# A change to a kernel

A Trainium2 kernel in Tile for eight cores. Each change is traced through the code before it is run; then its result is given, and at the end why.

## The inputs

From the reference program:

~~~python
kernel_name = 'mk_conv_seq_d2_conv_nchw1024_r2_ce673d'
~~~

The reference program's inputs, by name, type and shape, before any split over the cores:

~~~text
x: bfloat16 [32, 512, 14, 14]
L0_conv_w1: bfloat16 [128, 512, 1, 1]
L0_conv_b1: bfloat16 [128]
L0_conv_g1: bfloat16 [128]
L0_conv_be1: bfloat16 [128]
L0_conv_w2: bfloat16 [128, 128, 3, 3]
L0_conv_b2: bfloat16 [128]
L0_conv_g2: bfloat16 [128]
L0_conv_be2: bfloat16 [128]
L0_conv_w3: bfloat16 [512, 128, 1, 1]
L0_conv_b3: bfloat16 [512]
L0_conv_g3: bfloat16 [512]
L0_conv_be3: bfloat16 [512]
L0_conv_residual_scale: bfloat16 [1]
L1_conv_w1: bfloat16 [128, 512, 1, 1]
L1_conv_w2: bfloat16 [128, 128, 3, 3]
L1_conv_w3: bfloat16 [512, 128, 1, 1]
L1_conv_bias1b: bfloat16 [1]
L1_conv_bias2a: bfloat16 [1]
L1_conv_bias2b: bfloat16 [1]
L1_conv_bias3a: bfloat16 [1]
L1_conv_bias3b: bfloat16 [1]
L1_conv_rscale: bfloat16 [1]
L1_conv_rbias: bfloat16 [1]
~~~

## The kernel

This version passes the check below.

~~~python
from contextlib import ExitStack
import numpy as np
import concourse.bass as bass
import concourse.tile as tile
from concourse import mybir
from concourse.libnrt import (
    PhysicalAddress,
    get_dma_mask_from_physical,
    logical_to_physical_core_id,
)
BF = mybir.dt.bfloat16
F32 = mybir.dt.float32
ACTF = mybir.ActivationFunctionType
ALU = mybir.AluOpType
AX = mybir.AxisListType
ET = mybir.EngineType
N_CORES = 8
IMGS = 4
HW = 196
NJ = 4
NPIX = 32 * HW
EPS = 1e-5
def input_shard_spec():
    return {"x": (("core_a", "core_b", "hbm"), None, None, None)}
def kernel(tc, ins, outs):
    nc = tc.nc
    out = outs[0]
    x = ins["x"]
    GROUPS = [list(range(N_CORES))]
    const = np.zeros((97, 8), np.float32)
    for r in range(96):
        c = r % 12
        if c < 3 or c in (7, 10):
            const[r, 0] = (1.0 if c < 3 else 98.0) / NPIX
            const[r, 1] = -const[r, 0]
        else:
            const[r, 2] = 1.0 / NPIX
    const[96, 2] = 1.0
    const[:32, 3] = 1.0 / NPIX
    for r in range(64):
        const[r, 4 + (0, 1, 2, 0, 1, 3, 2, 3)[r % 8]] = 1.0 / NPIX
    const[64, 4:8] = 1.0
    const_dram = nc.inline_tensor(const)
    with ExitStack() as ctx:
        sb = ctx.enter_context(tc.sbuf_pool(name="sb", bufs=1))
        ps = ctx.enter_context(tc.psum_pool(name="ps", bufs=1))
        def bank(i, name, shape=(128, 512), dt=F32):
            return ps.tile(list(shape), dt, tag=f"b{i}", bufs=1, name=name)
        xs = [sb.tile([128, NJ, HW], BF, name=f"x{n}") for n in range(IMGS)]
        wl1 = sb.tile([128, 2176], BF, name="wl1")
        w1n = [sb.tile([128, 512], BF, name="w1n0")[:], wl1[:, 0:512]]
        w2n = [sb.tile([128, 1152], BF, name="w2n0")[:], wl1[:, 512:1664]]
        w3n = [sb.tile([128, 512], BF, name="w3n0")[:], wl1[:, 1664:2176]]
        cst = sb.tile([97, 8], F32, name="cst")
        identf = sb.tile([128, 128], F32, name="identf")
        identb = sb.tile([128, 128], BF, name="identb")
        gb = sb.tile([128, 12], BF, name="gb")
        gf = sb.tile([128, 12], F32, name="gf")
        obl = sb.tile([128, 3], BF, name="obl")
        bw = sb.tile([2, 3, 128], BF, name="bw")
        bsc = sb.tile([2, 3], BF, name="bsc")
        one2 = sb.tile([2, HW], BF, name="one2")
        rb2 = sb.tile([2, HW], BF, name="rb2")
        rsc = sb.tile([128, 1], BF, name="rsc")
        junk = sb.tile([128, 512], BF, name="junk")
        pace = sb.tile([128, 128], BF, name="pace")
        junkv = sb.tile([128, 512], BF, name="junkv")
        recv = [sb.tile([97, 128], F32, name=f"recv{k}") for k in range(2)]
        recvm = sb.tile([32, 128], F32, name="recvm")
        recvq = sb.tile([65, 128], F32, name="recvq")
        slots = sb.tile([128, 28, NJ, HW], BF, name="slots")
        def col(name):
            return ins[name].rearrange("(p o) -> p o", o=1)
        def load_x(eng, n, j0=0, j1=NJ):
            eng.dma_start(
                out=xs[n][:, j0:j1, :],
                in_=x[n].rearrange("(p j) h w -> p j (h w)", p=128)[:, j0:j1, :],
            )
        def load_w(eng, l, which):
            if which == 3:
                eng.dma_start(
                    out=w3n[l],
                    in_=ins[f"L{l}_conv_w3"].rearrange("(p j) i h w -> p (j i h w)", j=NJ),
                )
            else:
                t = (w1n if which == 1 else w2n)[l]
                eng.dma_start(
                    out=t, in_=ins[f"L{l}_conv_w{which}"].rearrange("o i h w -> o (i h w)")
                )
        for t in recv:
            nc.vector.memset(t[:], EPS)
        nc.vector.memset(recvq[:], EPS)
        nc.gpsimd.memset(identb[:], 1.0)
        nc.gpsimd.memset(identf[:], 1.0)
        nc.gpsimd.affine_select(
            out=identf[:], in_=identf[:], compare_op=ALU.is_equal, fill=0.0, base=0,
            pattern=[[-1, 128]], channel_multiplier=1,
        )
        nc.gpsimd.affine_select(
            out=identb[:], in_=identb[:], compare_op=ALU.is_equal, fill=0.0, base=0,
            pattern=[[-1, 128]], channel_multiplier=1,
        )
        load_w(nc.sync, 0, 1)
        load_x(nc.scalar, 0, 0, 2)
        load_x(nc.scalar, 0, 2, 4)
        nc.sync.dma_start(out=rsc[:], in_=col("L0_conv_residual_scale").to_broadcast([128, 1]))
        load_x(nc.sync, 1)
        load_x(nc.scalar, 2)
        load_x(nc.sync, 3, 0, 2)
        load_x(nc.sync, 3, 2, 4)
        nc.gpsimd.dma_start(out=cst[:], in_=const_dram[:, :])
        load_w(nc.sync, 0, 2)
        load_w(nc.sync, 0, 3)
        for c, nm in enumerate(["L0_conv_g1", "L0_conv_be1", "L0_conv_g2", "L0_conv_be2"]):
            nc.sync.dma_start(out=gb[:, c : c + 1], in_=col(nm))
        for c, nm in enumerate(["L0_conv_g3", "L0_conv_be3"]):
            nc.sync.dma_start(
                out=gb[:, 4 + 4 * c : 8 + 4 * c], in_=ins[nm].rearrange("(p j) -> p j", j=NJ)
            )
        BIAS = [["bias1b", "bias2b", "bias3b"], ["bias2a", "bias3a", "rbias"]]
        for i in range(2):
            for k in range(3):
                nc.sync.dma_start(
                    out=bsc[i : i + 1, k : k + 1], in_=col(f"L1_conv_{BIAS[i][k]}")
                )
        for k, nm in enumerate(("rscale", "bias3b", "rbias")):
            nc.sync.dma_start(
                out=obl[:, k : k + 1], in_=col(f"L1_conv_{nm}").to_broadcast([128, 1])
            )
        a1 = [sb.tile([128, 14, 14], BF, name=f"a1_{n}") for n in range(IMGS)]
        c1s = [sb.tile([128, 14, 14], BF, name=f"c1s{n}") for n in range(IMGS)]
        w1t = [sb.tile([128, NJ, 128], BF, name=f"w1t{l}") for l in range(2)]
        w2t = [sb.tile([128, 9, 128], BF, name=f"w2t{l}") for l in range(2)]
        w3t = [sb.tile([128, NJ, 128], BF, name=f"w3t{l}") for l in range(2)]
        obf = sb.tile([128, 3], F32, name="obf")
        rsf = obf[:, 0:1]
        sp = sb.tile([128, 2], F32, name="sp")
        g3 = sb.tile([128, 8], F32, name="g3")
        tiny = sb.tile([128, 2], F32, name="tiny")
        w1v = [w1n[l].rearrange("o (p j) -> o j p", j=NJ) for l in range(2)]
        w2v = [w2n[l].rearrange("o (i t) -> o t i", t=9) for l in range(2)]
        w3v = [w3n[l].rearrange("p (j i) -> p j i", j=NJ) for l in range(2)]
        with tc.collective(
            replica_groups=GROUPS,
            shared_outs=[
                recv[0][0:96, :], recv[1][0:96, :], recvm[:], recvq[0:64, :], slots[:],
            ],
            sems=4 + 7,
        ) as cc, tc.manual_schedule(engines={ET.PE, ET.Activation, ET.DVE, ET.Pool}):
            nc.vector.memset(junk[:], 0.0)
            zer = sb.tile([128, HW], BF, name="zer")
            nc.gpsimd.memset(zer[:], 0.0)
            nc.vector.memset(tiny[:], 1.0)
            nc.scalar.preload_act_table_set("natural_log_exp_and_others")
            def warm(p, k):
                for _ in range(k):
                    nc.tensor.matmul(
                        p[:, :], lhsT=junk[:, :128], rhs=junk[:], start=True, stop=True
                    )
            def transp(b, views, dst, engs):
                pt = bank(b, f"tr{nc.next_id()}", (128, 8, 128), BF)
                for i, v in enumerate(views):
                    nc.tensor.transpose(pt[:, i, :], v, identb[:])
                nb = len(views)
                if engs == "v":
                    nc.vector.tensor_copy(dst, pt[:, :nb, :])
                else:
                    nc.scalar.copy(dst, pt[:, :nb, :])
            def exchange(k, rows_ps, rsb, dst, eng="v"):
                if eng == "v":
                    nc.vector.tensor_copy(rsb[:], rows_ps)
                else:
                    nc.scalar.copy(rsb[:], rows_ps)
                inc = cc.remote_dma_broadcast_einops(
                    dst, rsb[:], remote_sem=cc.sems[k], repeat="R p c -> S (R p) c"
                )
                return inc
            def exchange_cols(k, st, tt, nr, dst):
                nc.vector.transpose(tt[:], st[:])
                inc = 0
                for b in range(4):
                    q = slice(32 * b, 32 * b + 32)
                    inc += cc.remote_dma_broadcast_einops(
                        dst[:, q], tt[32 * b : 32 * b + nr, :], remote_sem=cc.sems[k],
                        repeat="R c f -> S (R c) f",
                    )
                    trig[k].append(cc.last_trigger)
                return inc
            trig = {0: [], 1: [], 3: []}
            def arrived(k, *insts):
                for t in trig[k]:
                    for i in insts:
                        tc.declare_no_dep(
                            i.ins, t.ins, reason="own slot counted by the arrival semaphore"
                        )
            def bn_params(k, inc, gcol, bcol, red, wb):
                wt = cc.wait_inc(cc.sems[k], inc, acquire=[recv[k][0:96, :]])
                mm = nc.tensor.matmul(
                    red[:, 0:3], lhsT=recv[k][:], rhs=cst[:, 0:3], start=True, stop=True
                )
                arrived(k, wt, mm)
                warm(wb, 4)
                pr = sb.tile([128, 8], F32, name=f"pr{k}")
                nv, nmg, r, s, b = (pr[:, i : i + 1] for i in range(5))
                nc.vector.tensor_scalar(
                    out=nv, in0=red[:, 0:1], scalar1=red[:, 0:1], scalar2=red[:, 2:3],
                    op0=ALU.mult, op1=ALU.subtract,
                )
                nc.scalar.activation(r, nv, ACTF.Abs_reciprocal_sqrt)
                nc.vector.tensor_tensor(out=nmg, in0=red[:, 1:2], in1=gcol, op=ALU.mult)
                nc.vector.tensor_tensor(out=s, in0=r, in1=gcol, op=ALU.mult)
                nc.vector.scalar_tensor_tensor(
                    out=b, in0=r, scalar=nmg, in1=bcol, op0=ALU.mult, op1=ALU.add
                )
                return s, b
            TAPS = [4, 0, 1, 2, 3, 5, 6, 7, 8]
            def conv3x3(p, wt, src, first=True):
                pv = p[:, :HW].rearrange("p (h w) -> p h w", h=14)
                for i, t in enumerate(TAPS):
                    dy, dx = t // 3 - 1, t % 3 - 1
                    ya, yb, xa, xe = max(0, -dy), 14 - max(0, dy), max(0, -dx), 14 - max(0, dx)
                    nc.tensor.matmul(
                        pv[:, ya:yb, xa:xe], lhsT=wt[:, t, :],
                        rhs=src[:, ya + dy : yb + dy, xa + dx : xe + dx],
                        start=first and i == 0, stop=i == 8,
                    )
            def stats(p, st, n):
                if n == 3:
                    v = st[:, 6:12].rearrange("p (h s) -> p h s", s=3)
                    nc.vector.bn_stats(out=v, in_=p[:, :HW])
                    nc.vector.scalar_tensor_tensor(
                        out=v[:, :, 0], in0=v[:, :, 1], scalar=98.0, in1=v[:, :, 1],
                        op0=ALU.mult, op1=ALU.mult,
                    )
                    return
                nc.vector.reduce_sum(out=st[:, n : n + 1], in_=p[:, :HW], axis=AX.X)
                nc.scalar.activation(
                    junkv[:, :HW], p[:, :HW], ACTF.Square, accum_out=st[:, 3 + n : 4 + n]
                )
            y1 = [bank(n, f"y1_{n}") for n in range(IMGS)]
            warm(y1[3], 4)
            for b, j0, j1 in ((6, 0, 1), (5, 1, 2), (4, 2, 4)):
                transp(b, [w1v[0][:, j, :] for j in range(j0, j1)], w1t[0][:, j0:j1, :], "v")
            nc.scalar.activation(sp[:, 0:1], rsc[:], ACTF.Abs)
            nc.scalar.activation(sp[:, 0:1], sp[:, 0:1], ACTF.Exp, scale=-1.0)
            nc.scalar.activation(sp[:, 0:1], sp[:, 0:1], ACTF.Ln, bias=1.0)
            st1 = sb.tile([128, 32], F32, name="st1")
            st2 = sb.tile([128, 32], F32, name="st2")
            qc = sb.tile([128, 32], F32, name="qc")
            tt = [sb.tile([128, 32], F32, name=f"tt{k}") for k in range(3)]
            for t in (st1, st2, qc):
                nc.gpsimd.memset(t[:], 0.0)
            nc.gpsimd.tensor_scalar(
                out=sp[:, 1:2], in0=rsc[:], scalar1=0.0, scalar2=sp[:, 0:1],
                op0=ALU.max, op1=ALU.add,
            )
            for n in (0, 1, 2, 3):
                for j in range(NJ):
                    nc.tensor.matmul(
                        y1[n][:, :HW], lhsT=w1t[0][:, j, :], rhs=xs[n][:, j, :],
                        start=j == 0, stop=j == NJ - 1,
                    )
                stats(y1[n], st1, n)
            inc = exchange_cols(0, st1, tt[0], 12, recv[0][0:96, :])
            nc.scalar.preload_act_table_set("abs_reciprocal_sqrt_and_small")
            tr = bank(6, "trw2a", (128, 8, 128), BF)
            tr2 = bank(5, "trw2b", (128, 8, 128), BF)
            for t in range(5):
                nc.tensor.transpose(tr[:, t, :], w2v[0][:, t, :], identb[:])
            for t in range(5, 9):
                nc.tensor.transpose(tr2[:, t - 5, :], w2v[0][:, t, :], identb[:])
            nc.vector.tensor_copy(w2t[0][:, 0:5, :], tr[:, 0:5, :])
            nc.vector.tensor_copy(w2t[0][:, 5:9, :], tr2[:, 0:4, :])
            tr3 = bank(4, "trw3", (128, 8, 128), BF)
            for j in range(NJ):
                nc.tensor.transpose(tr3[:, j, :], w3v[0][:, j, :], identb[:])
            nc.gpsimd.tensor_copy(gf[:], gb[:])
            nc.gpsimd.tensor_scalar(
                out=g3[:], in0=gf[:, 4:12], scalar1=sp[:, 1:2], scalar2=None, op0=ALU.mult
            )
            xb = [sb.tile([128, 2, HW], F32, name=f"xb{n}") for n in range(IMGS)]
            def fold(n):
                for j in range(2):
                    nc.gpsimd.tensor_scalar(
                        out=xb[n][:, j, :], in0=xs[n][:, j, :], scalar1=g3[:, 4 + j : 5 + j],
                        scalar2=None, op0=ALU.add,
                    )
            fold(0)
            fold(1)
            nc.scalar.copy(w3t[0][:], tr3[:, 0:4, :])
            red1 = bank(7, "red1")
            warm(red1, 1)
            wb = bank(5, "warm1b")
            s1, b1 = bn_params(0, inc, gf[:, 0:1], gf[:, 1:2], red1, wb)
            def norm_relu(eng, dst, src, s, b, tmp, accum=None):
                if eng == "a":
                    nc.scalar.activation(dst, src, ACTF.Relu, bias=b, scale=s, accum_out=accum)
                else:
                    nc.vector.tensor_scalar(
                        out=tmp, in0=src, scalar1=s, scalar2=b, op0=ALU.mult, op1=ALU.add
                    )
            def img(ap):
                return ap.rearrange("p (h w) -> p h w", h=14)
            for n in range(IMGS):
                src = y1[n][:, :HW]
                if n % 2 == 0:
                    nc.scalar.activation(
                        a1[n][:], img(src), ACTF.Relu, bias=b1, scale=s1
                    )
                else:
                    tmp = sb.tile([128, HW], F32, name=f"t1_{n}")
                    nc.vector.tensor_scalar(
                        out=tmp[:], in0=src, scalar1=s1, scalar2=b1, op0=ALU.mult, op1=ALU.add
                    )
                    nc.vector.tensor_scalar(
                        out=a1[n][:], in0=img(tmp[:]), scalar1=0.0, scalar2=None,
                        op0=ALU.max,
                    )
            nc.vector.tensor_copy(wl1[0:1, 0:1665:832], s1[0:1, :].to_broadcast([1, 3]))
            for w in (1, 2, 3):
                load_w(nc.sync, 1, w)
            y2 = [bank(b, f"y2_{n}") for n, b in enumerate((4, 5, 0, 1))]
            for n in range(IMGS):
                conv3x3(y2[n], w2t[0], a1[n])
                stats(y2[n], st2, n)
                if n == 1:
                    nc.gpsimd.memset(one2[:], 1.0)
                    nc.gpsimd.memset(rb2[:], 1.0)
                    for k in range(3):
                        nc.gpsimd.tensor_copy(bw[:, k, :], bsc[:, k : k + 1].to_broadcast([2, 128]))
                    nc.gpsimd.tensor_copy(obf[:], obl[:])
                    nc.gpsimd.tensor_scalar(
                        out=rb2[0:1, :], in0=rb2[0:1, :], scalar1=obf[0:1, 0:1], scalar2=None,
                        op0=ALU.mult,
                    )
                    nc.gpsimd.tensor_scalar(
                        out=obf[:, 1:2], in0=obf[:, 1:2], scalar1=rsf, scalar2=obf[:, 2:3],
                        op0=ALU.mult, op1=ALU.add,
                    )
            inc = exchange_cols(1, st2, tt[1], 12, recv[1][0:96, :])
            tr = bank(6, "trw1", (128, 8, 128), BF)
            for j in range(NJ):
                nc.tensor.transpose(tr[:, j, :], w1v[1][:, j, :], identb[:])
            fold(2)
            fold(3)
            nc.vector.tensor_copy(w1t[1][:], tr[:, 0:4, :])
            tr = bank(2, "trw2c", (128, 8, 128), BF)
            tr2 = bank(3, "trw2d", (128, 8, 128), BF)
            for t in range(5):
                nc.tensor.transpose(tr[:, t, :], w2v[1][:, t, :], identb[:])
            for t in range(5, 9):
                nc.tensor.transpose(tr2[:, t - 5, :], w2v[1][:, t, :], identb[:])
            nc.scalar.copy(w2t[1][:, 0:5, :], tr[:, 0:5, :])
            nc.vector.tensor_copy(w2t[1][:, 5:9, :], tr2[:, 0:4, :])
            wb = bank(6, "warm2")
            warm(wb, 1)
            red2 = bank(7, "red2")
            wb = bank(3, "warm2b")
            s2, b2 = bn_params(1, inc, gf[:, 2:3], gf[:, 3:4], red2, wb)
            a2 = sb.tile([128, IMGS, HW], BF, name="a2")
            asum = sb.tile([128, IMGS], F32, name="asum")
            def act2(n, eng):
                src = y2[n][:, :HW]
                if eng == "a":
                    nc.scalar.activation(
                        a2[:, n, :], src, ACTF.Relu, bias=b2, scale=s2,
                        accum_out=asum[:, n : n + 1],
                    )
                else:
                    tmp = sb.tile([128, HW], F32, name=f"t2_{n}")
                    nc.vector.tensor_scalar(
                        out=tmp[:], in0=src, scalar1=s2, scalar2=b2, op0=ALU.mult, op1=ALU.add
                    )
                    nc.vector.scalar_tensor_tensor(
                        out=a2[:, n, :], in0=tmp[:], scalar=0.0, in1=zer[:], op0=ALU.max,
                        op1=ALU.add, accum_out=asum[:, n : n + 1],
                    )
            act2(2, "a")
            act2(3, "v")
            act2(0, "a")
            act2(1, "a")
            bn = sb.tile([128, 5, 2, 3], F32, name="bn")
            rsm = sb.tile([4, 128], F32, name="rsm")
            dve_tiles = {(0, 1): 0, (1, 1): 1, (2, 1): 2, (0, 0): 3, (1, 0): 4}
            act_cols = {(3, 1): 5, (2, 0): 6, (3, 0): 7}
            rowm = bank(7, "rowm")
            for c, order, banks in ((1, (0, 1, 2, 3), (2, 3, 6, 0)), (0, (0, 2, 1, 3), (1, 4, 5, 2))):
                for j, b in zip(order, banks):
                    p = bank(b, f"y3_{c}_{j}")
                    nc.tensor.matmul(
                        p[:, : 2 * HW], lhsT=w3t[0][:, j, :], rhs=a2[:, 2 * c : 2 * c + 2, :],
                        start=True, stop=True,
                    )
                    if (j, c) in dve_tiles:
                        nc.vector.bn_stats(out=bn[:, dve_tiles[j, c], :, :], in_=p[:, : 2 * HW])
                    else:
                        k = act_cols[j, c]
                        nc.scalar.activation(
                            junkv[:, : 2 * HW], p[:, : 2 * HW], ACTF.Square,
                            accum_out=qc[:, k : k + 1],
                        )
                if c == 1:
                    nc.tensor.matmul(
                        rowm[0:4, :128], lhsT=asum[:], rhs=identf[:], start=True, stop=True
                    )
                    incm = exchange(2, rowm[0:4, :128], rsm, recvm[:], "a")
            nc.vector.scalar_tensor_tensor(
                out=bn[:, :, :, 0], in0=bn[:, :, :, 1], scalar=float(HW), in1=bn[:, :, :, 1],
                op0=ALU.mult, op1=ALU.mult,
            )
            nc.vector.tensor_reduce(
                out=qc[:, 0:5], in_=bn[:, :, :, 0::2], axis=AX.XY, op=ALU.add
            )
            incq = exchange_cols(3, qc, tt[2], 8, recvq[0:64, :])
            tr = bank(6, "trw3b", (128, 8, 128), BF)
            for j in range(NJ):
                nc.tensor.transpose(tr[:, j, :], w3v[1][:, j, :], identb[:])
            nc.scalar.activation(w3t[1][:], tr[:, 0:4, :], ACTF.Copy, scale=rsf)
            wb = bank(3, "warm3a")
            warm(wb, 3)
            cc.wait_inc(cc.sems[2], incm, acquire=[recvm[:]])
            ma = bank(2, "ma")
            nc.tensor.matmul(ma[:, 0:1], lhsT=recvm[:], rhs=cst[0:32, 3:4], start=True, stop=True)
            mf = sb.tile([128, 2], F32, name="mf")
            mh = sb.tile([128, 3], BF, name="mh")
            nc.vector.tensor_copy(mh[:, 0:1], ma[:, 0:1])
            nc.vector.tensor_copy(mf[:, 0:1], ma[:, 0:1])
            nc.vector.tensor_tensor(out=mh[:, 1:2], in0=mf[:, 0:1], in1=mh[:, 0:1], op=ALU.subtract)
            nc.vector.tensor_tensor(out=mf[:, 1:2], in0=mf[:, 0:1], in1=mh[:, 0:1], op=ALU.subtract)
            nc.vector.tensor_tensor(out=mh[:, 2:3], in0=mf[:, 1:2], in1=mh[:, 1:2], op=ALU.subtract)
            a2c = sb.tile([128, IMGS, HW], BF, name="a2c")
            nc.vector.tensor_scalar(
                out=a2c[:, 0, :], in0=a2[:, 0, :], scalar1=mf[:, 0:1], scalar2=None, op0=ALU.subtract
            )
            SET = [(0, 3, 6, 7), (1, 4, 5, 2)]
            y3c = {}
            def Y(n):
                for h in range(2):
                    p = bank(SET[n % 2][h], f"y3c_{n}_{h}")
                    y3c[n, h] = p
                    for jj in range(2):
                        nc.tensor.matmul(
                            p[:, jj * HW : (jj + 1) * HW], lhsT=w3t[0][:, 2 * h + jj, :],
                            rhs=a2c[:, n, :], start=True, stop=True,
                        )
            warm(wb, 2)
            m3p = bank(2, "m3p")
            for j in range(NJ):
                nc.tensor.matmul(
                    m3p[:, 3 * j : 3 * j + 3], lhsT=w3t[0][:, j, :], rhs=mh[:], start=True, stop=True
                )
            nm3 = sb.tile([128, NJ], F32, name="nm3")
            msq = sb.tile([128, NJ], F32, name="msq")
            nc.vector.tensor_reduce(
                out=nm3[:], in_=m3p[:, 0:12].rearrange("p (j k) -> p j k", k=3), axis=AX.X, op=ALU.add
            )
            nc.vector.tensor_tensor(out=msq[:], in0=nm3[:], in1=nm3[:], op=ALU.mult)
            wt = cc.wait_inc(cc.sems[3], incq, acquire=[recvq[0:64, :]])
            red3 = bank(7, "red3")
            mm = nc.tensor.matmul(
                red3[:, 0:4], lhsT=recvq[:], rhs=cst[0:65, 4:8], start=True, stop=True
            )
            arrived(3, wt, mm)
            Y(0)
            wb = bank(4, "warm3")
            warm(wb, 1)
            v3 = sb.tile([128, NJ], F32, name="v3")
            r3 = sb.tile([128, NJ], F32, name="r3")
            s3 = sb.tile([128, NJ], F32, name="s3")
            nc.vector.tensor_tensor(out=v3[:], in0=red3[:, 0:4], in1=msq[:], op=ALU.subtract)
            nc.scalar.activation(r3[:], v3[:], ACTF.Abs_reciprocal_sqrt)
            nc.vector.tensor_scalar(
                out=a2c[:, 1:4, :], in0=a2[:, 1:4, :], scalar1=mf[:, 0:1], scalar2=None,
                op0=ALU.subtract,
            )
            nc.vector.tensor_tensor(out=s3[:], in0=r3[:], in1=g3[:, 0:4], op=ALU.mult)
            x1 = [sb.tile([128, NJ, HW], BF, name=f"x1_{n}") for n in range(IMGS)]
            c2 = [sb.tile([128, HW], BF, name=f"c2_{n}") for n in range(IMGS)]
            os_ = [sb.tile([128, NJ, HW], BF, name=f"o{n}") for n in range(IMGS)]
            c1b, c2b, c3b = {}, {}, {}
            tmps = {}
            def XA(n):
                t01 = sb.tile([128, 2, HW], F32, tag="t01", bufs=2, name=f"t01_{n}")
                t23 = sb.tile([128, 2, HW], BF, tag="t23", bufs=2, name=f"t23_{n}")
                u23 = sb.tile([128, 2, HW], BF, tag="u23", bufs=2, name=f"u23_{n}")
                for jj in range(2):
                    v = slice(jj * HW, (jj + 1) * HW)
                    nc.vector.scalar_tensor_tensor(
                        out=t01[:, jj, :], in0=y3c[n, 0][:, v], scalar=s3[:, jj : jj + 1],
                        in1=xb[n][:, jj, :], op0=ALU.mult, op1=ALU.add,
                    )
                    nc.scalar.activation(
                        t23[:, jj, :], y3c[n, 1][:, v], ACTF.Identity,
                        bias=g3[:, 6 + jj : 7 + jj], scale=s3[:, 2 + jj : 3 + jj],
                    )
                tmps[n] = t01, t23, u23
            def XR(n):
                nc.scalar.activation(x1[n][:, 0:2, :], tmps[n][0][:], ACTF.Relu)
            def XB(n):
                t01, t23, u23 = tmps[n]
                nc.vector.tensor_tensor(out=u23[:], in0=t23[:], in1=xs[n][:, 2:4, :], op=ALU.add)
                nc.vector.tensor_scalar(
                    out=x1[n][:, 2:4, :], in0=u23[:], scalar1=0.0, scalar2=None, op0=ALU.max
                )
            def C3bank(n, j):
                if n == 0:
                    if (n, j) not in c3b:
                        c3b[n, j] = bank((6, 7, 5, 2)[j], f"c3_{n}_{j}")
                    return c3b[n, j][:, :HW]
                h = j // 2
                if (n, h) not in c3b:
                    c3b[n, h] = bank(SET[n % 2][2 + h], f"c3_{n}_{h}")
                return c3b[n, h][:, (j % 2) * HW : (j % 2 + 1) * HW]
            def B3():
                for j in range(NJ):
                    nc.tensor.matmul(
                        C3bank(0, j), lhsT=bw[:, 2, :], rhs=rb2[:], start=True, stop=False
                    )
            def C1(n, j0=0, j1=NJ):
                if j0 == 0:
                    c1b[n] = bank(SET[n % 2][0], f"c1_{n}")
                p = c1b[n]
                if j0 == 0:
                    nc.tensor.matmul(
                        p[:, :HW], lhsT=bw[:, 0, :], rhs=one2[:], start=True, stop=False
                    )
                for j in range(j0, j1):
                    nc.tensor.matmul(
                        p[:, :HW], lhsT=w1t[1][:, j, :], rhs=x1[n][:, j, :],
                        start=False, stop=j == NJ - 1,
                    )
            def EV1(n):
                nc.scalar.copy(c1s[n][:], img(c1b[n][:, :HW]))
            def ID(n):
                if n == 0:
                    for j in range(NJ):
                        nc.tensor.matmul(
                            C3bank(0, j), lhsT=identb[:], rhs=x1[0][:, j, :], start=False, stop=False
                        )
                    return
                for h in range(2):
                    C3bank(n, 2 * h)
                    nc.tensor.matmul(
                        c3b[n, h][:, : 2 * HW], lhsT=identb[:], rhs=x1[n][:, 2 * h : 2 * h + 2, :],
                        start=True, stop=False,
                    )
            def C2(n):
                p = bank(SET[n % 2][1], f"c2b_{n}")
                c2b[n] = p
                nc.tensor.matmul(p[:, :HW], lhsT=bw[:, 1, :], rhs=one2[:], start=True, stop=False)
                conv3x3(p, w2t[1], c1s[n], False)
            def EV2(n):
                nc.scalar.copy(c2[n][:], c2b[n][:, :HW])
            def C3(n):
                for j in range(NJ):
                    nc.tensor.matmul(
                        C3bank(n, j), lhsT=w3t[1][:, j, :], rhs=c2[n][:],
                        start=False, stop=n == 0 or j % 2 == 1,
                    )
            def OUT(n):
                if n == 0:
                    for j in range(NJ):
                        if j % 2 == 0:
                            nc.vector.tensor_scalar(
                                out=os_[0][:, j, :], in0=C3bank(0, j), scalar1=0.0, scalar2=None,
                                op0=ALU.max,
                            )
                        else:
                            nc.scalar.activation(os_[0][:, j, :], C3bank(0, j), ACTF.Relu)
                    return
                nc.vector.tensor_scalar(
                    out=os_[n][:, 0:2, :],
                    in0=c3b[n, 0][:, : 2 * HW].rearrange("p (j f) -> p j f", j=2),
                    scalar1=obf[:, 1:2], scalar2=0.0, op0=ALU.add, op1=ALU.max,
                )
                nc.scalar.activation(
                    os_[n][:, 2:4, :], c3b[n, 1][:, : 2 * HW].rearrange("p (j f) -> p j f", j=2),
                    ACTF.Relu, bias=obf[:, 1:2],
                )
            XA(0)
            XR(0)
            XB(0)
            B3()
            Y(1)
            XA(1)
            XB(1)
            C1(0)
            EV1(0)
            XR(1)
            ID(0)
            C2(0)
            EV2(0)
            C1(1, 0, 2)
            C3(0)
            OUT(0)
            C1(1, 2, 4)
            EV1(1)
            Y(2)
            XA(2)
            XB(2)
            C2(1)
            EV2(1)
            XR(2)
            ID(1)
            C3(1)
            OUT(1)
            C1(2)
            EV1(2)
            Y(3)
            XA(3)
            XB(3)
            C2(2)
            EV2(2)
            XR(3)
            ID(2)
            C3(2)
            OUT(2)
            C1(3)
            EV1(3)
            C2(3)
            EV2(3)
            ID(3)
            C3(3)
            OUT(3)
            def rank_pa(arm, r):
                base = arm.logical - arm.logical % N_CORES
                phys = logical_to_physical_core_id(base + r, arm.node_id_4, trn_type="TRN2")
                return phys, PhysicalAddress.from_phys(phys, node_id=arm.node_id_4)
            ORD = (1, 3, 5, 7, 4, 2, 6)
            def pieces(n, k):
                return ((0, 2), (2, 4)) if n == 0 and k < 2 else ((0, 4),)
            for arm in tc.SwitchCoreId([ET.Pool]):
                me = arm.logical % N_CORES
                p0, pa0 = rank_pa(arm, 0)
                if me == 0:
                    for n in range(IMGS):
                        for k, r in enumerate(ORD):
                            one = get_dma_mask_from_physical(rank_pa(arm, r)[0], p0).bit_count()
                            cc.wait_inc(
                                cc.sems[4 + k], len(pieces(n, k)) * one,
                                acquire=[slots[:, 7 * n + k, :, :]],
                            )
                else:
                    mask = get_dma_mask_from_physical(arm.pa.phys, p0)
                    k = ORD.index(me)
                    for n in range(IMGS):
                        if k >= 2:
                            w = 64 if k < 4 else 128
                            nc.gpsimd.tensor_copy(pace[:, 0:w], os_[n][:, 3, 0:w])
                        for j0, j1 in pieces(n, k):
                            cc.remote_dma(
                                slots[:, 7 * n + k, j0:j1, :].rearrange("p j f -> p (j f)"),
                                os_[n][:, j0:j1, :].rearrange("p j f -> p (j f)"),
                                remote_sem=cc.sems[4 + k],
                                pid=pa0.pnc,
                                routing_id=pa0.rid,
                                dma_engine_mask=mask,
                            )
            pid = nc.sync.partition_id()
            with tc.If(pid == 0):
                def store(img, src):
                    nc.sync.dma_start(
                        out=out[img].rearrange("(p j) h w -> p j (h w)", p=128), in_=src
                    )
                store(0, os_[0][:])
                for n in range(IMGS):
                    for k, r in enumerate(ORD):
                        store(4 * r + n, slots[:, 7 * n + k, :, :])
                        if k == 4 and n + 1 < IMGS:
                            store(n + 1, os_[n + 1][:])
~~~

## The check

Each version is built for the chip and then run in the instruction-level simulator with its race detector on. The run must end, and the outputs must be finite and agree with the reference within bounds. A version can fail by a data race, a semaphore race, a deadlock, NaN or inf, wrong values, a read of memory that it has not written, or a refusal by the build. The simulator fills memory that was never written with NaN and refuses most reads of bytes that still belong to an earlier tile. Tile gives a tile its slot at its first write; tiles of one tag take their slots in the order in which the code first writes them, while other ready work may be reordered; a deadlock over slots is found when the kernel is built.

## Change 1, to the kernel above

~~~diff
--- before.py
+++ after.py
@@ -145,7 +145,7 @@
             shared_outs=[
                 recv[0][0:96, :], recv[1][0:96, :], recvm[:], recvq[0:64, :], slots[:],
             ],
-            sems=4 + 7,
+            sems=4 + 16,
         ) as cc, tc.manual_schedule(engines={ET.PE, ET.Activation, ET.DVE, ET.Pool}):
             nc.vector.memset(junk[:], 0.0)
             zer = sb.tile([128, HW], BF, name="zer")
@@ -627,19 +627,30 @@
                 phys = logical_to_physical_core_id(base + r, arm.node_id_4, trn_type="TRN2")
                 return phys, PhysicalAddress.from_phys(phys, node_id=arm.node_id_4)
             ORD = (1, 3, 5, 7, 4, 2, 6)
+            WAITS = [(0, k, k + 1) for k in range(7)]
+            WAITS += [(1, a, b) for a, b in ((0, 1), (1, 3), (3, 5), (5, 7))]
+            WAITS += [(2, a, b) for a, b in ((0, 2), (2, 5), (5, 7))]
+            WAITS += [(3, a, b) for a, b in ((0, 4), (4, 7))]
+            def arrival_sem(n, k):
+                for i, (m, lo, hi) in enumerate(WAITS):
+                    if m == n and lo <= k < hi:
+                        return cc.sems[4 + i]
             def pieces(n, k):
                 return ((0, 2), (2, 4)) if n == 0 and k < 2 else ((0, 4),)
             for arm in tc.SwitchCoreId([ET.Pool]):
                 me = arm.logical % N_CORES
                 p0, pa0 = rank_pa(arm, 0)
                 if me == 0:
-                    for n in range(IMGS):
-                        for k, r in enumerate(ORD):
-                            one = get_dma_mask_from_physical(rank_pa(arm, r)[0], p0).bit_count()
-                            cc.wait_inc(
-                                cc.sems[4 + k], len(pieces(n, k)) * one,
-                                acquire=[slots[:, 7 * n + k, :, :]],
-                            )
+                    for i, (n, lo, hi) in enumerate(WAITS):
+                        inc = sum(
+                            len(pieces(n, k))
+                            * get_dma_mask_from_physical(rank_pa(arm, ORD[k])[0], p0).bit_count()
+                            for k in range(lo, hi)
+                        )
+                        cc.wait_inc(
+                            cc.sems[4 + i], inc,
+                            acquire=[slots[:, 7 * n + lo : 7 * n + hi, :, :]],
+                        )
                 else:
                     mask = get_dma_mask_from_physical(arm.pa.phys, p0)
                     k = ORD.index(me)
@@ -651,7 +662,7 @@
                             cc.remote_dma(
                                 slots[:, 7 * n + k, j0:j1, :].rearrange("p j f -> p (j f)"),
                                 os_[n][:, j0:j1, :].rearrange("p j f -> p (j f)"),
-                                remote_sem=cc.sems[4 + k],
+                                remote_sem=arrival_sem(n, k),
                                 pid=pa0.pnc,
                                 routing_id=pa0.rid,
                                 dma_engine_mask=mask,
~~~

### Trace

1. The hunks, in order.
 - `sems=4 + 16`: the collective holds 20 semaphores instead of 11. No buffer, bank or tag changes.
 - `WAITS` and `arrival_sem`: a build-time Python list of triples (image, lo, hi) and a lookup that returns one of `cc.sems[4..19]`.
 - Arm of core 0: 28 waits become one per triple, each acquiring `slots[:, 7*n+lo : 7*n+hi, :, :]`.
 - Arms of cores 1 to 7: `remote_sem` becomes `arrival_sem(n, k)`. Source, destination, pid, routing id and mask stay.

2. Size of the list. The first line gives (0,0,1), (0,1,2), ... (0,6,7), which is 7 triples with i = 0..6. The next gives (1,0,1), (1,1,3), (1,3,5), (1,5,7), which is 4 with i = 7..10. Then (2,0,2), (2,2,5), (2,5,7) take i = 11..13. Then (3,0,4), (3,4,7) take i = 14, 15. The total is 16, so the highest index is `cc.sems[19]` and `4 + 16` allows 0..19. Index 3, used by `exchange_cols(3, ...)`, is not touched. The index question closes on `sems=4 + 16`.

3. Can `arrival_sem` return None, or match twice? For n=0 each k in 0..6 has its own interval. For n=1 the intervals cover 0; 1,2; 3,4; 5,6. For n=2 they cover 0,1; 2,3,4; 5,6. For n=3 they cover 0..3; 4..6. Every pair (n,k) falls in exactly one interval, so each remote DMA gets a semaphore.

4. Do counts agree? Core 1 is k=0. At n=0, `pieces(0,0)` has two parts, so two remote DMAs raise `sems[4]`. The receiver's first pass, i=0 with (0,0,1), sums `2 * bit_count(mask of core 1)`. Core 5 is k=2, and at n=0 one DMA raises `sems[6]`; the wait for i=2 takes 1 times its mask count. Middle trip: i=12 is (2,2,5), with senders ORD[2]=5, ORD[3]=7 and ORD[4]=4. Each sends one piece to `sems[16]`, and the sum has the same three mask counts. Last trip: i=15 is (3,4,7), with senders 4, 2 and 6 raising `sems[19]`, and three counts are summed. The senders use `get_dma_mask_from_physical(arm.pa.phys, p0)` and the receiver uses `rank_pa(arm, ORD[k])[0], p0`, which is the same per-sender expression as in the old receiver.

5. Python names in the sum. The generator binds its own `k`. `n` comes from `for i, (n, lo, hi) in enumerate(WAITS)`, and the sum is consumed before the loop advances. Assigning `inc` overwrites the result of the second `exchange_cols` call, but its last use, `bn_params(1, inc, ...)`, has already executed. `incm` and `incq` are separate names. In a sender arm `k = ORD.index(me)` is set before use, and `n` is the image loop. `arrival_sem` is called with (n, k) in that order and compares `m == n and lo <= k < hi`.

6. Can a wait be met by the wrong increments? Several senders now share a semaphore, for example cores 3 and 5 on `sems[12]` for i=8. The Trainium skill (DMA: Bandwidth & Descriptors) warns that an intermediate count does not tell which bytes have landed, and that two DMAs in flight on one semaphore can pass a wait meant for the first. That danger needs a threshold below the sum of everything in flight. Here each of the 16 semaphores is waited on once, and the threshold equals all increments ever sent to it: for i=8, core 3's count plus core 5's count. No subset reaches it. Two pieces on `sems[4]` also need both full counts. Image 1 of core 1 goes to `sems[11]`, so it cannot help image 0's wait. The old form, in which one semaphore served four images of one sender, is gone. The suspicion closes on the sum over `range(lo, hi)`.

7. Is any slot read without an acquire? Image 0 acquires 0..6 one at a time. Image 1 acquires 7; 8,9; 10,11; 12,13. Image 2 acquires 14,15; 16..18; 19,20. Image 3 acquires 21..24; 25..27. The union is 0..27 with no overlap. The stores read `slots[:, 7 * n + k, :, :]`. For (n=1,k=2), slot 9 is in the acquire of i=8, whose semaphore counts core 5's piece written to slot 7+2=9. For the last store, slot 27 is in i=15, which counts core 6. Acquired slots and counted senders coincide, because both use the same lo and hi.

8. Does merging waits form a cycle? Core 0's Pool waits in image order. A sender's Pool arm runs n = 0..3 with `pace` copies and remote DMAs and waits for nothing from core 0's tail. Holding core 0 at (1,1,3) until both cores 3 and 5 have sent is a delay only. The last exchange before it, `sems[3]`, is sent by core 0 from code ahead of the switch, so the senders can reach their tails. On core 0 the Sync stores follow the waits, and no wait reads what a store produces. `store(n + 1, os_[n+1][:])` reads local tiles that the waits do not touch.

9. Legality and space. The acquire operand keeps partition dim 0 and is a contiguous range of at most 4 slots x 784 bf16 elements inside `[128, 28, NJ, HW]`. Its last upper bound is 28, which is in bounds. No SBUF or PSUM tile is added. Nine more semaphores are taken. The skill gives 256 per NeuronCore, and with Tile's 27 processors plus 20 the number stays far below that. The allowance that the collective itself makes for `sems` is not visible, so a lower limit cannot be excluded from the lines.

10. Source lifetimes on the senders. `os_[n]` is an untagged single tile per image, written by `OUT(n)` and read by the remote DMA. Nothing rewrites it afterwards, and this relation does not change. Destination slots are each written by one sender, with distinct indices 7n+k.

11. Weighing. The riskiest new access is Sync's store of a slot in a merged group, such as slot 24, which now depends on a semaphore raised by cores 1, 3, 5 and 7 together. It closes on `for k in range(lo, hi)`, which counts all four, and on the acquire range 21..24. No step found a missing sender, a partial threshold, an uncovered slot or a cycle. What remains is an unseen builder limit on the semaphore count or on multi-slot acquires. The forecast is that the version passes.

Verdict before the run: it passes the check (chance of passing: 90 in 100).

### Result

The version passed the check.

## Why change 1 passed

A near version failed with a semaphore race:

~~~text
concourse.bass_interp.WorkerRaceCondition: Worker process crashed during simulation: 1 (exit code 1)
Worker 1 raised bass_rust.SemaphoreRace: SP (I-10478) waits for semaphore $105 collective_4_88 >= 32, which can be met by core 1 (I-734) (incremented it to 16), core 1 (I-735) (incremented it to 32) and also by core 1 (I-736) (incremented it to 48), core 1 (I-737) (incremented it to 64): on hardware the wait may pass after either.
~~~

From that version to this one:

~~~diff
--- before.py
+++ after.py
@@ -146,5 +146,5 @@
                 recv[0][0:96, :], recv[1][0:96, :], recvm[:], recvq[0:64, :], slots[:],
             ],
-            sems=4 + 7,
+            sems=4 + 16,
         ) as cc, tc.manual_schedule(engines={ET.PE, ET.Activation, ET.DVE, ET.Pool}):
             nc.vector.memset(junk[:], 0.0)
@@ -628,5 +628,12 @@
                 return phys, PhysicalAddress.from_phys(phys, node_id=arm.node_id_4)
             ORD = (1, 3, 5, 7, 4, 2, 6)
-            REACH = [16 if r < 4 else 8 for r in ORD]
+            WAITS = [(0, k, k + 1) for k in range(7)]
+            WAITS += [(1, a, b) for a, b in ((0, 1), (1, 3), (3, 5), (5, 7))]
+            WAITS += [(2, a, b) for a, b in ((0, 2), (2, 5), (5, 7))]
+            WAITS += [(3, a, b) for a, b in ((0, 4), (4, 7))]
+            def arrival_sem(n, k):
+                for i, (m, lo, hi) in enumerate(WAITS):
+                    if m == n and lo <= k < hi:
+                        return cc.sems[4 + i]
             def pieces(n, k):
                 return ((0, 2), (2, 4)) if n == 0 and k < 2 else ((0, 4),)
@@ -634,7 +641,16 @@
                 me = arm.logical % N_CORES
                 p0, pa0 = rank_pa(arm, 0)
-                for k, r in enumerate(ORD):
-                    assert get_dma_mask_from_physical(rank_pa(arm, r)[0], p0).bit_count() == REACH[k]
-                if me != 0:
+                if me == 0:
+                    for i, (n, lo, hi) in enumerate(WAITS):
+                        inc = sum(
+                            len(pieces(n, k))
+                            * get_dma_mask_from_physical(rank_pa(arm, ORD[k])[0], p0).bit_count()
+                            for k in range(lo, hi)
+                        )
+                        cc.wait_inc(
+                            cc.sems[4 + i], inc,
+                            acquire=[slots[:, 7 * n + lo : 7 * n + hi, :, :]],
+                        )
+                else:
                     mask = get_dma_mask_from_physical(arm.pa.phys, p0)
                     k = ORD.index(me)
@@ -647,10 +663,10 @@
                                 slots[:, 7 * n + k, j0:j1, :].rearrange("p j f -> p (j f)"),
                                 os_[n][:, j0:j1, :].rearrange("p j f -> p (j f)"),
-                                remote_sem=cc.sems[4 + k],
+                                remote_sem=arrival_sem(n, k),
                                 pid=pa0.pnc,
                                 routing_id=pa0.rid,
                                 dma_engine_mask=mask,
                             )
-            pid = nc.partition_id([ET.SP, ET.Pool])
+            pid = nc.sync.partition_id()
             with tc.If(pid == 0):
                 def store(img, src):
@@ -661,8 +677,4 @@
                 for n in range(IMGS):
                     for k, r in enumerate(ORD):
-                        cc.wait_inc(
-                            cc.sems[4 + k], len(pieces(n, k)) * REACH[k],
-                            acquire=[slots[:, 7 * n + k, :, :]],
-                        )
                         store(4 * r + n, slots[:, 7 * n + k, :, :])
                         if k == 4 and n + 1 < IMGS:
~~~

The riskiest place is the count on each arrival semaphore. By default `cc.wait_inc` executes nothing. It makes SP's stores of the acquired slots wait for the count, so that count must not be reachable by other increments that are ordered neither after the wait nor after the increments it counts.

The near version used `remote_sem=cc.sems[4 + k]` for all four images of a sender, and announced each image's count beside its `store`. Core 1 sends image 0 in two pieces of 16, so SP waited for `>= 32`. The message shows I-734 and I-735 reaching 32, then I-736 and I-737 reaching 48 and 64, which are likely images 1 and 2. Nothing orders the increments of those later sends after core 0's wait or after the increments it counts, so different increments can meet it.

Here `arrival_sem(n, k)` gives each of the 16 groups its own semaphore, announced once. The sum over `range(lo, hi)` equals every increment it receives in this tail. Image 1 of core 1 goes to `cc.sems[11]`, away from image 0's `cc.sems[4]`.

The deciding rule is a threshold that no other increments can meet unless they are ordered after the wait or after the counted ones; the message names other increments that can meet the near version's. The Trainium skill (DMA: Bandwidth & Descriptors) gives the same warning for DMAs sharing a semaphore.

The kernel before the change also shared `cc.sems[4 + k]`, but announced inside the arm. A dependent after the join waits for the largest total that the arms announce, here 32 + 3 x 16 = 80 for core 1, which no subset reaches. This version also announces inside the arm, so its diff from the near version holds two differences that bear on the fault.

On a chip. No chip run of this version is shown, and a pass in the simulator leaves that open.

The trace in hindsight. The forecast was right. Step 6 decided it: one wait per semaphore, with a threshold equal to all that is sent to it. Steps 3, 4 and 7 supply the matching groups, counts and slots, and their numbers recount correctly.

Step 8 is false in "Core 0's Pool waits in image order" and "Holding core 0 at (1,1,3)". `cc.wait_inc` holds no engine by default; core 0's later accesses to the acquired slots wait. Its conclusion that no cycle arises still holds.

The pass settles the open doubts of steps 9 and 11 about a builder limit on 20 semaphores, and that of step 11 about acquires over several slots. The trace named no second fault.

To carry over. When arrivals are regrouped over semaphores, check for each count that a dependent waits for that any increment of that semaphore that it does not count is ordered after the wait or after the counted increments, and that sender lookup, sum and acquired range use the same bounds.
